# A change to a kernel

A Trainium2 kernel in raw Bass. Each change is traced through the code before it is run; then its result is given, and at the end why.

## The inputs

The reference program's inputs, by name, type and shape:

~~~text
x: float32 [100000, 64]
src: int32 [50000]
dst: int32 [50000]
edge_attr_16: float32 [50000, 16]
L0_gnn_W_l: float32 [64, 64]
L0_gnn_b_l: float32 [64]
L0_gnn_W_r: float32 [64, 64]
L0_gnn_b_r: float32 [64]
L0_gnn_W_e: float32 [16, 64]
L0_gnn_att: float32 [4, 16]
L0_gnn_bias: float32 [64]
L0_gnn_gamma: float32 [64]
L0_gnn_beta: float32 [64]
L1_gnn_W: float32 [64, 64]
L1_gnn_b: float32 [64]
~~~

## The kernel

This version passes the check below. Parts that the changes do not touch are left out, as marked.

~~~python
from contextlib import ExitStack
import concourse.bass as bass
from concourse import mybir
F32 = mybir.dt.float32
I32 = mybir.dt.int32
U32 = mybir.dt.uint32
ALU = mybir.AluOpType
ACT = mybir.ActivationFunctionType
AX_X = mybir.AxisListType.X
P = 128
N = 100000
E = 50000
D = 64
ED = 16
H = 4
C = D // H
TILES = 49
BLOCKS = -(-E // (P * TILES))
EP = BLOCKS * P * TILES
GROUP = 7
GROUPS = TILES // GROUP
ALLT = BLOCKS * TILES
CNT = D
DEN = D + 1
REC = D + 1 + H
ROW = D + 1
ROWS = 24
DVE_ROWS = 4
DVE_ROWS_X = 3
CHUNK = P * ROWS
CHUNKS = -(-N // CHUNK)
ZROWS = -(-N // (P * BLOCKS * GROUPS))
NT = P * ZROWS * BLOCKS * GROUPS
BIG = 1.0e30
SKIP = float(1 << 20)
LN_EPS = 1e-5
BN_EPS = 1e-5
SLOPE = 0.2
def build(nc, x, src, dst, ea, W_l, b_l, W_r, b_r, W_e, att, bias, gamma, beta, W2, b2, agg, x1t, out):
    ctx = ExitStack()
    with ctx:
        def sb(name, shape, dt=F32):
            return ctx.enter_context(nc.sbuf_tensor(name, shape, dt))
        def psum(name, shape):
            return ctx.enter_context(nc.psum_tensor(name, shape, F32))
        def sem(name):
            return ctx.enter_context(nc.semaphore(name))
        waits_passed = sem("waits_passed")
        def wait_alone(eng, signal, count):
            eng.wait_ge(signal, count)
            eng.sem_inc(waits_passed, 1)
        rec_flat = sb("rec", [P, ALLT * REC])
        rec = rec_flat[:, :].rearrange("p (t c) -> p t c", c=REC)
        src_i = sb("src_i", [P, ALLT + TILES], I32)
        row_i = sb("row_i", [P, ALLT], I32)
        dstg_i = sb("dstg_i", [P, ALLT + TILES], I32)
        same = sb("same", [P, ALLT])
        first = sb("first", [P, ALLT])
        pen = sb("pen", [P, 2, TILES])
        is_end = sb("is_end", [P, ALLT])
# ... lines 61 to 67 left out
        w_2 = sb("w_2", [P, 2 * D])
        block_first = sb("block_first", [1, BLOCKS], I32)
        chunk_first = sb("chunk_first", [1, CHUNKS], I32)
        blocks_f = sb("blocks_f", [1, CHUNKS])
# ... lines 72 to 81 left out
        small = [small[g % 2] for g in range(GROUPS - 1)] + [small[2]]
        pk = sb("pk", [P, 2, REC])
        pm = sb("pm", [P, 2, H])
        row_m = sb("row_m", [H, 2 * P])
        run_m = sb("run_m", [H, P + 1])
        row_v = sb("row_v", [REC, 2 * P])
        run_v = sb("run_v", [REC, P + 1])
        carry = sb("carry", [P, REC])
        statd = sb("statd", [P, ROWS, 6])
        nw = [sb(f"nw{s}", [P, 8, ROWS]) for s in range(2)]
        work = sb("work", [P, 8 * ROWS * ROW + 3 * ROWS * D])
        def pieces(sizes, at=0):
            views = []
            for n in sizes:
                views.append(work[:, at:at + n])
                at += n
            return views
# ... lines 99 to 103 left out
        edge = pieces(edge_sizes)
        zero = work[:, sum(edge_sizes):sum(edge_sizes) + ZROWS * ROW]
        dst_i, prev_i, next_i = (v.bitcast(I32) for v in pieces([ALLT] * 3))
        block_in = work[0:1, 3 * ALLT:3 * ALLT + CHUNKS * BLOCKS].rearrange("p (m k) -> p m k", k=BLOCKS)
        xg = edge[0:GROUPS]
        edge = edge[GROUPS - 3:]
        sq = edge[3].rearrange("p (t c) -> p t c", c=D)
        hn, hT = edge[4], edge[5]
        zs = edge[6].rearrange("p (t c) -> p t c", c=D)
        wide = edge[7]
        logit, rfac, ffac = (v.rearrange("p (h t) -> p h t", h=H) for v in edge[8:11])
        ffac_t, wide_d = (v.rearrange("p (t h) -> p t h", h=H) for v in edge[11:13])
        expo = edge[13].rearrange("p (j h t) -> p j h t", j=3, h=H)
        mx = edge[14].rearrange("p (h t) -> p h t", h=H)
        end_blk = edge[15]
        ps_t = psum("ps_t", [P, 1536])
        ps_z = psum("ps_z", [P, 1536])
        ps_e = psum("ps_e", [P, 512])
        ps_c = psum("ps_c", [P, 512])
        ps_o = [ps_t[0:1, 1024:1024 + D], ps_z[0:1, 1024:1024 + D]]
        def t3(ap, c):
            return ap.rearrange("p (t c) -> p t c", c=c)
        def rows_of(ap):
            return t3(ap, ROW)[:, :, 0:D]
        def over_c(ap, n):
            return ap.unsqueeze(len(ap.shape)).to_broadcast(list(ap.shape) + [n])
        def over_r(ap, n):
            return ap.unsqueeze(1).to_broadcast([ap.shape[0], n] + list(ap.shape[1:]))
# ... lines 132 to 135 left out
        chunks_known = sem("chunks_known")
        agg_zeroed = sem("agg_zeroed")
        with nc.Block() as block:
            @block.sync
            def _(sp):
                def per_edge(ap):
                    return ap.rearrange("(k p t) -> p k t", p=P, t=TILES)
                def tile3(t):
                    return t[:, 0:ALLT].rearrange("p (k t) -> p k t", t=TILES)
                sp.dma_start(tile3(dst_i), per_edge(dst[1:1 + EP])).then_inc(edges_in, 16)
                sp.dma_start(tile3(prev_i), per_edge(dst[0:EP])).then_inc(edges_in, 16)
                sp.dma_start(tile3(next_i), per_edge(dst[2:2 + EP])).then_inc(edges_in, 16)
                sp.dma_start(tile3(src_i), per_edge(src)).then_inc(edges_in, 16)
                every = dst[1:1 + EP].rearrange("(k r) -> k r", r=P * TILES)
                sp.dma_start(block_first[:, :], every[:, 0:1].rearrange("k o -> o k"),
                             allow_slow_non_contiguous=True).then_inc(edges_in, 16)
            @block.scalar
            def _(act):
                act.wait_ge(cleared, 4)
                act.dma_start(w_h[0:D, 0:D], W_l).then_inc(weights_in, 16)
                act.dma_start(w_h[0:D, D:2 * D], W_l).then_inc(weights_in, 16)
                act.dma_start(w_h[D:2 * D, D:2 * D], W_r).then_inc(weights_in, 16)
                for j in range(GROUP):
                    act.dma_start(w_ea[j * ED:(j + 1) * ED, j * 2 * D + D:(j + 1) * 2 * D], W_e).then_inc(weights_in, 16)
                k0 = GROUP * ED
                for j in range(GROUP):
                    act.dma_start(w_ea[k0:k0 + 1, j * 2 * D:j * 2 * D + D], b_l.unsqueeze(0)).then_inc(weights_in, 16)
                    act.dma_start(w_ea[k0:k0 + 1, j * 2 * D + D:(j + 1) * 2 * D], b_l.unsqueeze(0)).then_inc(weights_in, 16)
                    act.dma_start(w_ea[k0 + 1:k0 + 2, j * 2 * D + D:(j + 1) * 2 * D], b_r.unsqueeze(0)).then_inc(weights_in, 16)
                act.dma_start(w_2[0:D, 0:D], W2).then_inc(weights_in, 16)
                act.dma_start(w_2[D:2 * D, D:2 * D], W2).then_inc(weights_in, 16)
                act.dma_start(att_b[:, :], att.rearrange("h c -> (h c)").partition_broadcast(P)).then_inc(weights_in, 16)
                act.dma_start(b2_b[:, :], b2.partition_broadcast(P)).then_inc(weights_in, 16)
                act.wait_ge(weights_in, 16 * (3 + GROUP + 3 * GROUP + 4))
            @block.gpsimd
            def _(pool):
                pool.memset(ident[:, :], 0.0).then_inc(ident_zero, 1)
                pool.wait_ge(ident_zero, 1)
                pool.affine_select(out=ident[:, :], in_=ident[:, :], compare_op=ALU.not_equal, fill=1.0,
                                   base=0, pattern=[[-1, P]], channel_multiplier=1).then_inc(ident_zero, 1)
                pool.iota(chunk_first[:, :], pattern=[[-CHUNK, CHUNKS]], base=(CHUNKS - 1) * CHUNK,
                          channel_multiplier=0).then_inc(chunks_known, 1)
                pool.wait_ge(chunks_known, 1)
                pool.memset(chunk_first[:, 0:1], N - CHUNK).then_inc(chunks_known, 1)
                pool.wait_ge(ident_zero, 2)
            @block.vector
            def _(dve):
                dve.memset(zero, 0.0).then_inc(cleared, 1)
                dve.memset(w_h[:, :], 0.0).then_inc(cleared, 1)
                dve.memset(w_ea[:, :], 0.0).then_inc(cleared, 1)
                dve.memset(w_2[:, :], 0.0).then_inc(cleared, 1)
                dve.memset(ones[:, :], 1.0)
                dve.memset(eps[:, :], LN_EPS)
                dve.memset(stat_sum[:, :], 0.0)
                dve.memset(run_m[:, :], -BIG)
                dve.memset(run_v[:, :], 0.0)
                for s in range(2):
                    dve.memset(ea_in[s][:, GROUP * ED:GROUP * ED + 2], 1.0)
                dve.memset(src_i[:, ALLT:ALLT + TILES], 0)
                dve.memset(dstg_i[:, ALLT:ALLT + TILES], 0)
                dve.wait_ge(edges_in, 80)
                dve.wait_ge(chunks_known, 2)
                dve.tensor_tensor(same[:, :], dst_i[:, :], prev_i[:, :], ALU.is_equal)
                dve.tensor_tensor(is_end[:, :], dst_i[:, :], next_i[:, :], ALU.not_equal)
                dve.tensor_tensor(block_in, over_r(block_first[:, :], CHUNKS),
                                  over_c(chunk_first[:, :], BLOCKS), ALU.is_ge)
                before = t3(prev_i[:, :], TILES)[:, :, 0]
                dve.tensor_tensor(t3(first[:, :], TILES), t3(dst_i[:, :], TILES), over_c(before, TILES), ALU.is_equal)
                dve.tensor_scalar(dstg_i[:, 0:ALLT], dst_i[:, :], float(N - 1), None, ALU.min)
                dve.drain()
                dve.reduce_sum(blocks_f[:, :], block_in, AX_X)
                dve.tensor_scalar(dis_dst[:, :], is_end[:, :], -SKIP, SKIP, ALU.mult, ALU.add)
                dve.drain()
                dve.tensor_copy(blocks_needed[:, :], blocks_f[:, :])
                dve.tensor_tensor(row_i[:, :], dst_i[:, :], dis_dst[:, :], ALU.add)
                dve.drain()
        def slot_use(k, g):
            return k * (GROUPS - GROUPS // 2) + g // 2 if g % 2 == 0 else k * (GROUPS // 2) + g // 2
        def norm_sums(dve, st, out, n):
            half = D // 2
            dve.tensor_tensor(out[:, 0, 0:n], st[:, 0:n, 1], st[:, 0:n, 4], ALU.add)
            dve.tensor_tensor(out[:, 1, 0:n], st[:, 0:n, 1], st[:, 0:n, 4], ALU.subtract)
            dve.tensor_tensor(out[:, 6, 0:n], st[:, 0:n, 2], st[:, 0:n, 5], ALU.add)
            dve.drain()
            dve.tensor_tensor(out[:, 1, 0:n], out[:, 1, 0:n], out[:, 1, 0:n], ALU.mult)
            dve.drain()
            return dve.scalar_tensor_tensor(out=out[:, 2, 0:n], in0=out[:, 1, 0:n], scalar=half / 2.0,
                                            in1=out[:, 6, 0:n], op0=ALU.mult, op1=ALU.add)
        def scan_over_partitions(dve, row, run, n, op0, op1, ps):
            dve.tensor_copy(row[0:n, :], ps[0:n, 0:2 * P])
            dve.tensor_copy(run[0:n, 0:1], run[0:n, P:P + 1])
            dve.drain()
            return dve.tensor_tensor_scan(run[0:n, 1:P + 1], row[0:n, P:2 * P], row[0:n, 0:P], run[0:n, 0:1], op0, op1)
# ... lines 229 to 232 left out
        ea_turned = [sem(f"ea_turned{s}") for s in range(2)]
        var_ready = sem("var_ready")
        std_ready = sem("std_ready")
        scale_ready = sem("scale_ready")
        h_ready = sem("h_ready")
        hT_psum = sem("hT_psum")
        hT_ready = sem("hT_ready")
        ea_t_ready = sem("ea_t_ready")
        z_psum = sem("z_psum")
        z_ready = sem("z_ready")
        zs_free = sem("zs_free")
        max_rows = sem("max_rows")
        max_rows_t = sem("max_rows_t")
        max_run = sem("max_run")
        max_carry = sem("max_carry")
        expo_in = sem("expo_in")
        expo_out = sem("expo_out")
        sum_rows = sem("sum_rows")
        sum_rows_t = sem("sum_rows_t")
        sum_run = sem("sum_run")
        sum_carry = sem("sum_carry")
        o_ready = sem("o_ready")
        o_squared = sem("o_squared")
        degree_ready = sem("degree_ready")
        degree_std = sem("degree_std")
        o_blocks_made = sem("o_blocks_made")
        edges_done = sem("edges_done")
        stats_psum = sem("stats_psum")
        def over_groups(eng, group, finish_block, before):
            def one_block(k, last):
                for g in range(1, GROUPS):
                    group(k, g)
                before(k, last)
                if not last:
                    group(k + 1, 0)
                finish_block(k)
            group(0, 0)
            with eng.Fori(0, BLOCKS - 1) as k:
                one_block(k, False)
            one_block(BLOCKS - 1, True)
        def chunk_at(ap, w, m):
            start = N - CHUNK if isinstance(m, int) and m == 0 else (CHUNKS - 1 - m) * CHUNK if isinstance(m, int) \
                else (CHUNKS - 1) * CHUNK - m * CHUNK
            return ap[bass.ds(start, CHUNK), :].rearrange("(p r) c -> p (r c)", p=P)
        def over_chunks(eng, step, behind=2):
            peeled = 5
            def fixed(m):
                def at(lag):
                    c = m - lag
                    return (c, c % 2, c // 2, c % 4, c // 4) if 0 <= c < CHUNKS else None
                return at
            def looped(i, j):
                def at(lag):
                    c = j - lag
                    return (i * 4 + c, c % 2, i * 2 + c // 2, c % 4, i + c // 4)
                return at
            for m in range(peeled):
                step(fixed(m))
            assert (CHUNKS - peeled) % 4 == 0
            with eng.Fori(0, (CHUNKS - peeled) // 4) as i:
                for j in range(peeled, peeled + 4):
                    step(looped(i, j))
            for m in range(CHUNKS, CHUNKS + behind):
                step(fixed(m))
        def first_use(u):
            return isinstance(u, int) and u == 0
        def dense_sems(tag):
            return {n: [sem(f"{tag}_{n}{s}") for s in range(slots)]
                    for n, slots in (("landed", 4), ("free", 4), ("sums_landed", 2), ("sums_free", 2), ("made", 2), ("stored", 2))}
        def dense_loads(sp, q, table, w, tiles, stored_blocks):
            def load(at):
                if at(0):
                    m, s, u, s4, u4 = at(0)
                    sp.wait_ge(q["free"][s4], u4 + 1)
                    sp.dma_start(tiles[s4][:, 0:ROWS * w], chunk_at(table, w, m)).then_inc(q["landed"][s4], 16)
                    sp.wait_ge(q["sums_free"][s], u + 1)
                    sp.wait_ge(stored_blocks, sp.value_load(blocks_needed[0:1, bass.ds(m, 1)], min_val=1, max_val=BLOCKS))
                    sp.dma_start(ad[s], chunk_at(agg, ROW, m)).then_inc(q["sums_landed"][s], 16)
            over_chunks(sp, load)
        def dense_store(eng, q, table, w, chunk):
            m, s, u, _, _ = chunk
            eng.wait_ge(q["made"][s], u + 1)
            eng.dma_start(chunk_at(table, w, m), od[s][:, 0:ROWS * w]).then_inc(q["stored"][s], 16)
            if first_use(u) and s == 0:
                eng.wait_ge(q["stored"][0], 16)
        def scatter_blocks(pool, stored, stored_blocks, block_ready):
            def finished(j):
                pool.wait_ge(stored[j % 2], 16 * TILES * (j // 2 + 1))
                pool.sem_inc(stored_blocks, 1)
            for j in range(BLOCKS):
                pool.wait_ge(block_ready, j + 1)
                for t in range(TILES):
                    a = j * TILES + t
                    pool.indirect_dma_start(
                        agg, bass.IndirectOffsetOnAxis(ap=row_i[:, a:a + 1].bitcast(U32), axis=0),
                        rec[:, a, 0:ROW], None, bounds_check=N - 1, oob_is_err=False).then_inc(stored[j % 2], 16)
                    if j and t == 2:
                        finished(j - 1)
            finished(BLOCKS - 1)
        def row_stats(dve, tile, w, s):
            for r in range(ROWS):
                dve.bn_stats(statd[:, r, :], tile[:, r * w:r * w + D])
            dve.drain()
            return norm_sums(dve, statd, nw[s], ROWS)
        def normalize_rows(act, tile, w, s, rows):
            for r in rows:
                last = act.activation(hd[s][:, r * D:(r + 1) * D], tile[:, r * w:r * w + D], ACT.Relu,
                                      bias=nw[s][:, 5, r:r + 1], scale=nw[s][:, 4, r:r + 1])
            return last
        def scale_rows(dve, tile, w, s, rows):
            for r in range(rows):
                dve.tensor_scalar(hd[s][:, r * D:(r + 1) * D], tile[:, r * w:r * w + D],
                                  nw[s][:, 4, r:r + 1], nw[s][:, 5, r:r + 1], ALU.mult, ALU.add)
        bn_var = sem("bn_var")
        bn_std = sem("bn_std")
        bn_row = sem("bn_row")
        bn_psum = sem("bn_psum")
        o_stored = [sem(f"o_stored{j}") for j in range(2)]
        o_blocks = sem("o_blocks")
        x1_o = sem("x1_o")
        vecs_in = sem("vecs_in")
        vecs_copied = sem("vecs_copied")
        x1_sum = sem("x1_sum")
        x1_scale = sem("x1_scale")
        x1_h = sem("x1_h")
        x1_h_own = sem("x1_h_own")
        x1_var = sem("x1_var")
        x1_std = sem("x1_std")
        x1_gelu = sem("x1_gelu")
        q = dense_sems("x1")
        z = [ps_t, ps_z]
        oa = sT
        with nc.Block() as block:
            @block.sync
            def _(sp):
                ea_r = ea.rearrange("(k p t) c -> k p (t c)", p=P, t=TILES)
                with sp.Fori(0, BLOCKS) as k:
                    for g in range(GROUPS):
                        s, use = g % 2, slot_use(k, g)
                        sp.wait_ge(ea_turned[s], use + 1)
                        sp.dma_start(ea_in[s][:, 0:GROUP * ED],
                                     ea_r[bass.ds(k, 1), :, g * GROUP * ED:(g + 1) * GROUP * ED]
                                     .rearrange("k p c -> p (k c)")).then_inc(ea_landed[s], 16)
                        sp.dma_start(agg[bass.ds((k * GROUPS + g) * (P * ZROWS), P * ZROWS), :]
                                     .rearrange("(p r) c -> p (r c)", p=P), zero).then_inc(agg_zeroed, 16)
                for j, v in enumerate((bias, gamma, beta)):
                    sp.dma_start(vecs[:, j, :], v.unsqueeze(0)).then_inc(vecs_in, 16)
                sp.wait_ge(edges_done, 1)
                dense_loads(sp, q, x, D, xd, o_blocks)
            @block.gpsimd
            def _(pool):
                with pool.Fori(0, BLOCKS) as k:
                    for g in range(GROUPS):
                        s = g
                        wait_alone(pool, idx_staged, k * GROUPS + (g + 1))
                        wait_alone(pool, xg_free[g], k + 1)
                        for t in range(GROUP):
                            for side in range(2):
                                a = (2 * t + side) * D
                                i = side * GROUP + t
                                pool.indirect_dma_start(
                                    xg[s][:, a:a + D], None, x,
                                    bass.IndirectOffsetOnAxis(ap=idx_stage[s][:, i:i + 1].bitcast(U32), axis=0),
                                    bounds_check=N - 1, oob_is_err=False).then_inc(gathered[s], 16)
                pool.wait_ge(agg_zeroed, 16 * BLOCKS * GROUPS)
                scatter_blocks(pool, o_stored, o_blocks, o_blocks_made)
            @block.scalar
            def _(act):
                def normalize(k, g):
                    s, n = g, k * GROUPS + (g + 1)
                    act.wait_ge(var_ready, n)
                    act.activation(small[g][:, 3, :], small[g][:, 2, :], ACT.Sqrt, bias=eps[:, :],
                                   scale=1.0 / D).then_inc(std_ready, 1)
                    act.wait_ge(scale_ready, n)
                    act.wait_ge(hT_psum, n)
                    for r in range(2 * GROUP):
                        last = act.activation(hn[:, r * D:(r + 1) * D], xg[s][:, r * D:(r + 1) * D], ACT.Relu,
                                              bias=small[g][:, 5, r:r + 1], scale=small[g][:, 4, r:r + 1])
                    last.then_inc(h_ready, 1)
                    act.drain().then_inc(xg_free[s], 1)
                def take_z(k, g):
                    n = k * GROUPS + (g + 1)
                    wait_alone(act, z_psum, n)
                    z = t3(ps_z[:, 0:GROUP * 2 * D], 2 * D)
                    act.activation(rec[:, bass.ds(k * TILES + g * GROUP, GROUP), 0:D], z[:, :, 0:D], ACT.Copy)
                    act.wait_ge(zs_free, n)
                    act.activation(zs, z[:, :, D:2 * D], ACT.Copy).then_inc(z_ready, 1)
                def take_turned(k, g):
                    s, use, n = g % 2, slot_use(k, g), k * GROUPS + (g + 1)
                    act.wait_ge(ea_turned[s], use + 2)
                    act.activation(ea_t[:, :], ps_e[0:GROUP * ED + 2, 0:P], ACT.Copy).then_inc(ea_t_ready, 1)
                    act.wait_ge(hT_psum, n + 1)
                    act.activation(hT, ps_t[:, 0:GROUP * P], ACT.Copy).then_inc(hT_ready, 1)
                def group(k, g):
                    normalize(k, g)
                    if g:
                        take_z(k, g - 1)
                    take_turned(k, g)
                def finish_block(k):
                    act.wait_ge(expo_in, k + 1)
                    act.activation(expo, expo, ACT.Exp).then_inc(expo_out, 1)
                    act.wait_ge(degree_ready, k + 1)
                    act.activation(pen[:, 0, :], pen[:, 1, :], ACT.Sqrt).then_inc(degree_std, 1)
                    wait_alone(act, o_ready, k + 1)
                    act.activation(t3(wide, D), rec[:, bass.ds(k * TILES, TILES), 0:D], ACT.Square).then_inc(o_squared, 1)
                over_groups(act, group, finish_block, lambda k, last: take_z(k, GROUPS - 1))
                act.wait_ge(bn_var, 1)
                act.activation(bn[:, 4, :], bn[:, 1, :], ACT.Sqrt, bias=eps[0:1, :], scale=1.0).then_inc(bn_std, 1)
                def step(at):
                    if at(1):
                        m, s, _, s4, _ = at(1)
                        act.wait_ge(x1_scale, m + 1)
                        normalize_rows(act, xd[s4], D, s, range(DVE_ROWS_X, ROWS // 2))
                    if at(2):
                        m, s, u, _, _ = at(2)
                        act.wait_ge(x1_sum, m + 1)
                        if not first_use(u):
                            act.wait_ge(q["stored"][s], u * 16)
                        act.activation(rows_of(od[s]), t3(z[s][:, :], D), ACT.Gelu).then_inc(x1_gelu, 1)
                    if at(1):
                        m, s, _, s4, _ = at(1)
                        normalize_rows(act, xd[s4], D, s, range(ROWS // 2, ROWS)).then_inc(x1_h, 1)
                    if at(0):
                        m, s, _, _, _ = at(0)
                        act.wait_ge(x1_var, m + 1)
                        act.activation(nw[s][:, 3, 0:ROWS], nw[s][:, 2, 0:ROWS], ACT.Sqrt, bias=eps[:, :],
                                       scale=1.0 / D).then_inc(x1_std, 1)
                    if at(3):
                        dense_store(act, q, x1t, ROW, at(3))
                over_chunks(act, step, 3)
                for s in range(2):
                    act.wait_ge(q["stored"][s], 16 * ((CHUNKS + 1 - s) // 2))
            @block.tensor
            def _(pe):
                for s in range(2):
                    pe.sem_inc(ea_turned[s], 1)
                pe.sem_inc(hT_psum, 1)
                pe.sem_inc(stats_psum, 1)
                def group(k, g):
                    s, use, n = g % 2, slot_use(k, g), k * GROUPS + (g + 1)
                    pe.wait_ge(ea_landed[s], (use + 1) * 16)
                    pe.transpose(ps_e[0:GROUP * ED + 2, 0:P], ea_in[s][:, :], ident[:, :]).then_inc(ea_turned[s], 1)
                    pe.wait_ge(h_ready, n)
                    for t in range(GROUP):
                        last = pe.transpose(ps_t[:, t * P:(t + 1) * P], hn[:, t * P:(t + 1) * P], ident[:, :])
                    last.then_inc(hT_psum, 1)
                    pe.wait_ge(ea_t_ready, n)
                    pe.wait_ge(z_ready, n)
                    for a, b in ((0, 4), (4, GROUP)):
                        pe.matmul(ps_z[:, a * P:b * P], ea_t[:, :], w_ea[:, a * P:b * P], start=True, stop=False,
                                  skip_group_check=True)
                    pe.wait_ge(hT_ready, n)
                    for t in range(GROUP):
                        last = pe.matmul(ps_z[:, t * P:(t + 1) * P], hT[:, t * P:(t + 1) * P], w_h[:, :],
                                         start=False, stop=True, skip_group_check=True)
                    last.then_inc(z_psum, 1)
                def finish_block(k):
                    wait_alone(pe, max_rows, k + 1)
                    for j in range(2):
                        last = pe.transpose(ps_c[0:H, j * P:(j + 1) * P], pm[:, j, :], ident[:, :])
                    last.then_inc(max_rows_t, 1)
                    wait_alone(pe, max_run, k + 1)
                    pe.transpose(ps_e[:, 0:H], run_m[:, 0:P], ident[0:H, 0:H]).then_inc(max_carry, 1)
                    wait_alone(pe, sum_rows, k + 1)
                    for j in range(2):
                        last = pe.transpose(ps_c[0:REC, j * P:(j + 1) * P], pk[:, j, :], ident[:, :])
                    last.then_inc(sum_rows_t, 1)
                    wait_alone(pe, sum_run, k + 1)
                    pe.transpose(ps_e[:, 0:REC], run_v[:, 0:P], ident[0:REC, 0:REC]).then_inc(sum_carry, 1)
                    pe.wait_ge(o_squared, k + 1)
                    for j in range(2):
                        for t in range(TILES):
                            rhs = rec[:, bass.ds(k * TILES + t, 1), 0:D].rearrange("p t c -> p (t c)") if j == 0 else \
                                wide[:, t * D:(t + 1) * D]
                            last = pe.matmul(ps_o[j], end_blk[:, t:t + 1], rhs,
                                             start=(t == 0), stop=(t == TILES - 1))
                    last.then_inc(stats_psum, 1)
                over_groups(pe, group, finish_block, lambda k, last: None)
                pe.wait_ge(bn_row, 1)
                pe.matmul(ps_c[:, 0:2 * D], ones[:, :], bn_ab[:, :, :].rearrange("p j c -> p (j c)"),
                          start=True, stop=True).then_inc(bn_psum, 1)
                pe.wait_ge(vecs_copied, 1)
                def step(at):
                    if at(0):
                        m, s, u, _, _ = at(0)
                        if not first_use(u):
                            pe.wait_ge(x1_gelu, m - 1)
                        for j in range(ROWS * D // 512):
                            pe.matmul(z[s][:, j * 512:(j + 1) * 512], ones[:, :], b_rows[:, :], start=True, stop=False)
                        pe.wait_ge(x1_o, m + 1)
                        for j in range(ROWS * D // 512):
                            pe.matmul(z[s][:, j * 512:(j + 1) * 512], ident[:, :], oa[:, j * 512:(j + 1) * 512],
                                      start=False, stop=False)
                        pe.wait_ge(x1_h, m + 1)
                        pe.wait_ge(x1_h_own, m + 1)
                        for j in range(ROWS * D // 512):
                            last = pe.matmul(z[s][:, j * 512:(j + 1) * 512], ident[:, :], hd[s][:, j * 512:(j + 1) * 512],
                                             start=False, stop=True)
                        last.then_inc(x1_sum, 1)
                over_chunks(pe, step)
            @block.vector
            def _(dve):
                def stage_indices(k, g):
                    a = k * TILES + g * GROUP
                    dve.tensor_copy(idx_stage[g][:, 0:GROUP], src_i[:, bass.ds(a, GROUP)])
                    dve.tensor_copy(idx_stage[g][:, GROUP:2 * GROUP], dstg_i[:, bass.ds(a, GROUP)]).then_inc(idx_staged, 1)
                def layer_norm(k, g):
                    s, n = g, k * GROUPS + (g + 1)
# ... lines 541 to 551 left out
                def logits(k, g):
                    n = k * GROUPS + (g + 1)
                    dve.wait_ge(z_ready, n + 1)
                    dve.scalar_tensor_tensor(out=sq[:, 0:GROUP, :], in0=zs, scalar=SLOPE, in1=zs,
                                             op0=ALU.mult, op1=ALU.max)
                    dve.drain().then_inc(zs_free, 1)
                    dve.tensor_tensor(sq[:, GROUP:2 * GROUP, :], sq[:, 0:GROUP, :], over_r(att_b[:, :], GROUP), ALU.mult)
                    dve.drain()
                    dve.reduce_sum(logit[:, :, g * GROUP:(g + 1) * GROUP].rearrange("p h t -> p t h"),
                                   sq[:, GROUP:2 * GROUP, :].rearrange("p t (h c) -> p t h c", h=H), AX_X)
                    dve.drain()
# ... lines 563 to 567 left out
                def add_stats(k):
                    dve.wait_ge(stats_psum, k + 1)
                    for j in range(2):
                        part = stat_sum[:, j * D:(j + 1) * D]
                        dve.tensor_tensor(part, part, ps_o[j], ALU.add)
                def group(k, g):
                    if g == 1:
                        layer_norm(k, 1)
                    if 0 < g < GROUPS - 1:
                        layer_norm(k, g + 1)
                    if g:
                        logits(k, g - 1)
                def before_next(k, last):
                    if not last:
                        layer_norm(k + 1, 0)
                    logits(k, GROUPS - 1)
                def finish_block(k):
                    blk = bass.ds(k * TILES, TILES)
                    add_stats(k)
                    dve.tensor_scalar(pen[:, 0, :], same[:, blk], -1.0, BIG, ALU.add, ALU.mult)
# ... lines 588 to 598 left out
                    dve.wait_ge(max_carry, k + 1)
                    dve.tensor_copy(mx[:, :, 0], ps_e[:, 0:H])
                    dve.drain()
                    came = over_c(mx[:, :, 0], TILES)
# ... lines 603 to 610 left out
                    dve.drain()
                    dve.tensor_scalar(expo, expo, 0.0, None, ALU.min).then_inc(expo_in, 1)
                    dve.wait_ge(expo_out, k + 1)
                    dve.tensor_tensor(rfac[:, :, :], expo[:, 0, :, :], over_r(same[:, blk], H), ALU.mult)
                    dve.tensor_tensor(ffac[:, :, :], expo[:, 1, :, :], over_r(first[:, blk], H), ALU.mult)
                    ex_t = expo[:, 2, :, :].rearrange("p h t -> p t h")
                    heads = rec[:, blk, 0:D].rearrange("p t (h c) -> p t h c", h=H)
                    dve.tensor_tensor(heads, heads, over_c(ex_t, C), ALU.mult)
                    dve.tensor_copy(rec[:, blk, DEN:DEN + H], ex_t)
                    dve.tensor_scalar(rec[:, blk, CNT], same[:, blk], 0.0, 1.0, ALU.mult, ALU.add)
                    dve.tensor_copy(end_blk[:, :], is_end[:, blk])
                    dve.drain()
                    for c in range(REC):
                        decay = same[:, blk] if c == CNT else rfac[:, c // C if c < D else c - DEN, :]
                        col = rec[:, blk, c]
                        dve.tensor_tensor_scan(col, decay, col, 0.0, ALU.mult, ALU.add)
                    dve.drain()
                    at_end = bass.ds(k * TILES + TILES - 1, 1)
                    dve.tensor_copy(pk[:, 0, :], rec[:, at_end, :].rearrange("p t c -> p (t c)"))
                    last = ffac[:, :, TILES - 1]
                    dve.tensor_copy(pk[:, 1, 0:D].rearrange("p (h c) -> p h c", h=H), over_c(last, C))
                    dve.tensor_copy(pk[:, 1, DEN:DEN + H], last)
                    dve.tensor_copy(pk[:, 1, CNT:CNT + 1], first[:, at_end])
                    dve.tensor_copy(ffac_t[:, :, :], ffac[:, :, :].rearrange("p h t -> p t h"))
                    dve.drain().then_inc(sum_rows, 1)
                    dve.wait_ge(sum_rows_t, k + 1)
                    scan_over_partitions(dve, row_v, run_v, REC, ALU.mult, ALU.add, ps_c).then_inc(sum_run, 1)
                    dve.wait_ge(sum_carry, k + 1)
                    dve.tensor_copy(carry[:, :], ps_e[:, 0:REC])
                    dve.drain()
                    w4 = wide.rearrange("p (t h c) -> p t h c", h=H, c=C)
                    dve.tensor_tensor(w4, over_c(ffac_t[:, :, :], C),
                                      over_r(carry[:, 0:D].rearrange("p (h c) -> p h c", h=H), TILES), ALU.mult)
                    dve.tensor_tensor(wide_d[:, :, :], ffac_t[:, :, :], over_r(carry[:, DEN:DEN + H], TILES), ALU.mult)
                    dve.scalar_tensor_tensor(out=rec[:, blk, CNT], in0=first[:, blk], scalar=carry[:, CNT:CNT + 1],
                                             in1=rec[:, blk, CNT], op0=ALU.mult, op1=ALU.add)
                    dve.drain()
                    dve.tensor_scalar(pen[:, 1, :], rec[:, blk, CNT], 1.0, None, ALU.add).then_inc(degree_ready, 1)
                    dve.tensor_tensor(rec[:, blk, 0:D], rec[:, blk, 0:D], t3(wide, D), ALU.add)
                    dve.scalar_tensor_tensor(out=wide_d[:, :, :], in0=wide_d[:, :, :], scalar=1e-16,
                                             in1=rec[:, blk, DEN:DEN + H], op0=ALU.add, op1=ALU.add)
                    dve.drain()
                    dve.reciprocal(wide_d[:, :, :], wide_d[:, :, :])
                    dve.drain()
                    dve.tensor_tensor(heads, heads, over_c(wide_d[:, :, :], C), ALU.mult).then_inc(o_ready, 1)
                    dve.wait_ge(degree_std, k + 1)
                    dve.reciprocal(dis_dst[:, blk], pen[:, 0, :])
                    dve.drain()
                    dve.tensor_scalar(rec[:, blk, CNT], dis_dst[:, blk], -1.0, None, ALU.add)
                    dve.drain().then_inc(o_blocks_made, 1)
                for j in range(2):
                    dve.memset(ps_o[j], 0.0)
                dve.drain()
                layer_norm(0, 0)
                over_groups(dve, group, finish_block, before_next)
                add_stats(BLOCKS)
                dve.drain().then_inc(edges_done, 1)
                mean, var, sq_m, rstd = (bn[:, j, :] for j in range(4))
                dve.tensor_scalar(mean, stat_sum[:, 0:D], 1.0 / N, None, ALU.mult)
                dve.drain()
                dve.tensor_tensor(sq_m, mean, mean, ALU.mult)
# ... lines 672 to 690 left out
                def sums(chunk):
                    m, s, _, s4, u4 = chunk
                    dve.wait_ge(q["landed"][s4], (u4 + 1) * 16)
                    row_stats(dve, xd[s4], D, s).then_inc(x1_var, 1)
                def scale_shift(chunk):
                    m, s, u, s4, u4 = chunk
                    scale, shift = nw[s][:, 4, 0:ROWS], nw[s][:, 5, 0:ROWS]
                    if not first_use(u):
                        dve.wait_ge(x1_h, m - 1)
                    dve.wait_ge(x1_std, m + 1)
# ... lines 701 to 704 left out
                    dve.drain().then_inc(x1_scale, 1)
                    if not first_use(u):
                        dve.wait_ge(x1_sum, m - 1)
                    scale_rows(dve, xd[s4], D, s, DVE_ROWS_X)
                    dve.drain()
                    own = hd[s][:, 0:DVE_ROWS_X * D]
                    dve.tensor_scalar(own, own, 0.0, None, ALU.max).then_inc(x1_h_own, 1)
                def scale_o(chunk):
                    m, s, u, _, _ = chunk
                    dve.wait_ge(q["sums_landed"][s], (u + 1) * 16)
                    if not (isinstance(m, int) and m == 0):
                        dve.wait_ge(x1_sum, m)
                    dve.tensor_tensor(t3(oa, D), rows_of(ad[s]), over_r(bn_b[:, :], ROWS), ALU.mult).then_inc(x1_o, 1)
                    dve.tensor_scalar(nw[s][:, 7, 0:ROWS], t3(ad[s], ROW)[:, :, CNT], 1.0, None, ALU.add)
                    dve.drain().then_inc(q["sums_free"][s], 1)
                def add_x(chunk):
                    m, s, u, s4, _ = chunk
                    dve.wait_ge(x1_gelu, m + 1)
                    dve.tensor_copy(t3(od[s], ROW)[:, :, D], nw[s][:, 7, 0:ROWS])
                    dve.tensor_tensor(rows_of(od[s]), t3(xd[s4][:, 0:ROWS * D], D), rows_of(od[s]), ALU.add)
                    dve.drain().then_inc(q["made"][s], 1)
                    dve.drain().then_inc(q["free"][s4], 1)
                def step(at):
                    if at(1):
                        scale_shift(at(1))
                    if at(3):
                        add_x(at(3))
                    if at(1):
                        scale_o(at(1))
                    if at(0):
                        sums(at(0))
# ... lines 736 to 763 left out
        f = dense_sems("out")
        with nc.Block() as block:
            @block.sync
            def _(sp):
                sp.wait_ge(m_blocks_made, BLOCKS)
                dense_loads(sp, f, x1t, ROW, xd, m_blocks)
            @block.gpsimd
            def _(pool):
                with pool.Fori(0, BLOCKS) as k:
                    for g in range(GROUPS):
                        s = g
                        wait_alone(pool, idx2_staged, k * GROUPS + (g + 1))
                        wait_alone(pool, x1g_free[g], k + 1)
                        for t in range(GROUP):
                            pool.indirect_dma_start(
                                xg[s][:, t * ROW:(t + 1) * ROW], None, x1t,
                                bass.IndirectOffsetOnAxis(ap=idx_stage[s][:, t:t + 1].bitcast(U32), axis=0),
                                bounds_check=N - 1, oob_is_err=False).then_inc(gathered2[s], 16)
                scatter_blocks(pool, m_stored, m_blocks, m_blocks_made)
            @block.scalar
            def _(act):
                with act.Fori(0, BLOCKS) as k:
                    for g in range(GROUPS):
                        s, n = g, k * GROUPS + (g + 1)
                        act.wait_ge(var2_ready, n)
                        act.activation(small[g][:, 3, 0:GROUP], small[g][:, 2, 0:GROUP], ACT.Sqrt, bias=eps[:, :],
                                       scale=1.0 / D).then_inc(std2_ready, 1)
                        wait_alone(act, scale2_ready, n)
                        for r in range(GROUP):
                            last = act.activation(rec[:, bass.ds(k * TILES + (g * GROUP + r), 1), 0:D]
                                                  .rearrange("p t c -> p (t c)"), xg[s][:, r * ROW:r * ROW + D], ACT.Relu,
                                                  bias=small[g][:, 5, r:r + 1], scale=small[g][:, 4, r:r + 1])
                        last.then_inc(h2_ready, 1)
                        act.drain().then_inc(x1g_free[s], 1)
                def step(at):
                    if at(0):
                        m, s, u, s4, _ = at(0)
                        act.wait_ge(out_var, m + 1)
                        act.activation(nw[s][:, 3, 0:ROWS], nw[s][:, 2, 0:ROWS], ACT.Sqrt, bias=eps[:, :],
                                       scale=1.0 / D).then_inc(out_std, 1)
                        act.wait_ge(out_scale, m + 1)
                        if not first_use(u):
                            act.wait_ge(s_psum, m - 1)
                        normalize_rows(act, xd[s4], ROW, s, range(DVE_ROWS, ROWS // 2))
                    if at(1):
                        m = at(1)[0]
                        act.wait_ge(s_psum, m + 1)
                        act.activation(sT, ps_t[:, :], ACT.Copy).then_inc(sT_ready, 1)
                    if at(0):
                        m, s, u, s4, _ = at(0)
                        normalize_rows(act, xd[s4], ROW, s, range(ROWS // 2, ROWS)).then_inc(out_h, 1)
                    if at(2):
                        dense_store(act, f, out, D, at(2))
                over_chunks(act, step)
                for s in range(2):
                    act.wait_ge(f["stored"][s], 16 * ((CHUNKS + 1 - s) // 2))
            @block.tensor
            def _(pe):
                with pe.Fori(0, BLOCKS) as k:
                    wait_alone(pe, rows2, k + 1)
                    for j in range(2):
                        last = pe.transpose(ps_c[0:D, j * P:(j + 1) * P], pk[:, j, 0:D], ident[:, :])
                    last.then_inc(rows2_t, 1)
                    wait_alone(pe, run2, k + 1)
                    pe.transpose(ps_e[:, 0:D], run_v[0:D, 0:P], ident[0:D, 0:D]).then_inc(carry2, 1)
                def step(at):
                    if at(0):
                        m, s, _, _, _ = at(0)
                        wait_alone(pe, out_s, m + 1)
                        for j in range(ROWS // 2):
                            last = pe.transpose(ps_t[:, j * P:(j + 1) * P], hd[s][:, j * P:(j + 1) * P], ident[:, :])
                        last.then_inc(s_psum, 1)
                        pe.wait_ge(y_taken, m + 1)
                        pe.wait_ge(sT_ready, m + 1)
                        for j in range(ROWS // 2):
                            last = pe.matmul(ps_z[:, j * P:(j + 1) * P], sT[:, j * P:(j + 1) * P], w_2[:, :],
                                             start=True, stop=True)
                        last.then_inc(y_psum, 1)
                over_chunks(pe, step)
            @block.vector
            def _(dve):
                dve.memset(run_v[:, :], 0.0)
                for g in range(GROUPS):
                    dve.sem_inc(x1g_free[g], 1)
                    dve.tensor_copy(idx_stage[g][:, 0:GROUP], src_i[:, g * GROUP:(g + 1) * GROUP]).then_inc(idx2_staged, 1)
                with dve.Fori(0, BLOCKS) as k:
                    blk = bass.ds(k * TILES, TILES)
                    for g in range(GROUPS):
                        s, n = g, k * GROUPS + (g + 1)
                        dve.wait_ge(gathered2[g], (k + 1) * (GROUP * 16))
                        dve.tensor_copy(idx_stage[g][:, 0:GROUP], src_i[:, bass.ds((k + 1) * TILES + g * GROUP, GROUP)])\
                            .then_inc(idx2_staged, 1)
                        for r in range(GROUP):
# ... lines 857 to 868 left out
                    for c in range(D):
                        col = rec[:, blk, c]
                        dve.tensor_tensor_scan(col, same[:, blk], col, 0.0, ALU.mult, ALU.add)
                    dve.drain()
# ... lines 873 to 888 left out
                def sums(chunk):
                    m, s, _, s4, u4 = chunk
                    dve.wait_ge(f["landed"][s4], (u4 + 1) * 16)
                    row_stats(dve, xd[s4], ROW, s).then_inc(out_var, 1)
# ... lines 893 to 908 left out
                def add_sum(chunk):
                    m, s, u, s4, _ = chunk
                    dve.wait_ge(f["sums_landed"][s], (u + 1) * 16)
                    dve.wait_ge(out_h, m + 1)
                    dve.scalar_tensor_tensor(out=t3(hd[s], D), in0=t3(hd[s], D), scalar=0.0, in1=rows_of(ad[s]),
                                             op0=ALU.max, op1=ALU.add).then_inc(out_s, 1)
                    dve.drain().then_inc(f["sums_free"][s], 1)
                def add_bias(chunk):
                    m, s, u, s4, _ = chunk
                    if not first_use(u):
                        dve.wait_ge(f["stored"][s], u * 16)
                    dve.tensor_tensor(t3(od[s][:, 0:ROWS * D], D), rows_of(xd[s4]), over_r(b2_b[:, :], ROWS), ALU.add)
                    dve.drain().then_inc(f["free"][s4], 1)
                def finish(chunk):
                    m, s, _, _, _ = chunk
                    dve.wait_ge(y_psum, m + 1)
                    dve.tensor_tensor(od[s][:, 0:ROWS * D], od[s][:, 0:ROWS * D], ps_z[:, :], ALU.add)\
                        .then_inc(f["made"][s], 1)
                    dve.drain().then_inc(y_taken, 1)
                def step(at):
                    if at(0):
                        sums(at(0))
                        scale_shift(at(0))
                    if at(1):
                        add_sum(at(1))
                    if at(2):
                        finish(at(2))
                    if at(1):
                        add_bias(at(1))
# ... lines 938 to 943 left out
_INS = ["x", "src", "dst", "edge_attr_16", "L0_gnn_W_l", "L0_gnn_b_l", "L0_gnn_W_r", "L0_gnn_b_r", "L0_gnn_W_e",
        "L0_gnn_att", "L0_gnn_bias", "L0_gnn_gamma", "L0_gnn_beta", "L1_gnn_W", "L1_gnn_b"]
def kernel(**inputs):
# ... lines 947 to 956 left out
    aps = [nc.dram_tensor(f"in_{n}", arrays[n].shape, mybir.dt.from_np(arrays[n].dtype), kind="ExternalInput").ap()
           for n in _INS]
    agg = nc.dram_tensor("agg", (NT, ROW), F32, kind="Internal").ap()
    x1t = nc.dram_tensor("x1t", (N, ROW), F32, kind="Internal").ap()
    out = nc.dram_tensor("out_x", (N, D), F32, kind="ExternalOutput").ap()
# ... lines 962 to 965 left out
~~~

## The check

Each version is built for the chip and then run in the instruction-level simulator with its race detector on. The run must end, and the outputs must be finite and agree with the reference within bounds. A version can fail by a data race, a semaphore race, a deadlock, NaN or inf, wrong values, a read of memory that it has not written, or a refusal by the build. The simulator fills memory that was never written with NaN and refuses most reads of bytes that still belong to an earlier tile.

## Change 1, to the kernel above

~~~diff
--- before.py
+++ after.py
@@ -26,11 +26,12 @@
 ROW = D + 1
 ROWS = 24
 DVE_ROWS = 4
-DVE_ROWS_X = 3
+DVE_ROWS_X = 5
 CHUNK = P * ROWS
 CHUNKS = -(-N // CHUNK)
-ZROWS = -(-N // (P * BLOCKS * GROUPS))
-NT = P * ZROWS * BLOCKS * GROUPS
+STAT_STEP = -(-2 * TILES // (GROUPS - 1))
+ZROWS = -(-N // (P * (BLOCKS - 1) * GROUPS))
+NT = P * ZROWS * (BLOCKS - 1) * GROUPS
 BIG = 1.0e30
 SKIP = float(1 << 20)
 LN_EPS = 1e-5
@@ -257,8 +258,9 @@
         degree_std = sem("degree_std")
         o_blocks_made = sem("o_blocks_made")
         edges_done = sem("edges_done")
+        carry_taken = sem("carry_taken")
         stats_psum = sem("stats_psum")
-        def over_groups(eng, group, finish_block, before):
+        def over_groups(eng, group, finish_block, before, peeled=0):
             def one_block(k, last):
                 for g in range(1, GROUPS):
                     group(k, g)
@@ -267,8 +269,10 @@
                     group(k + 1, 0)
                 finish_block(k)
             group(0, 0)
-            with eng.Fori(0, BLOCKS - 1) as k:
+            for k in range(peeled):
                 one_block(k, False)
+            with eng.Fori(0, BLOCKS - 1 - peeled) as k:
+                one_block(k + peeled if peeled else k, False)
             one_block(BLOCKS - 1, True)
         def chunk_at(ap, w, m):
             start = N - CHUNK if isinstance(m, int) and m == 0 else (CHUNKS - 1 - m) * CHUNK if isinstance(m, int) \
@@ -366,15 +370,19 @@
             @block.sync
             def _(sp):
                 ea_r = ea.rearrange("(k p t) c -> k p (t c)", p=P, t=TILES)
-                with sp.Fori(0, BLOCKS) as k:
+                def loads(k, last):
                     for g in range(GROUPS):
                         s, use = g % 2, slot_use(k, g)
                         sp.wait_ge(ea_turned[s], use + 1)
                         sp.dma_start(ea_in[s][:, 0:GROUP * ED],
                                      ea_r[bass.ds(k, 1), :, g * GROUP * ED:(g + 1) * GROUP * ED]
                                      .rearrange("k p c -> p (k c)")).then_inc(ea_landed[s], 16)
-                        sp.dma_start(agg[bass.ds((k * GROUPS + g) * (P * ZROWS), P * ZROWS), :]
-                                     .rearrange("(p r) c -> p (r c)", p=P), zero).then_inc(agg_zeroed, 16)
+                        if not last:
+                            sp.dma_start(agg[bass.ds((k * GROUPS + g) * (P * ZROWS), P * ZROWS), :]
+                                         .rearrange("(p r) c -> p (r c)", p=P), zero).then_inc(agg_zeroed, 16)
+                with sp.Fori(0, BLOCKS - 1) as k:
+                    loads(k, False)
+                loads(BLOCKS - 1, True)
                 for j, v in enumerate((bias, gamma, beta)):
                     sp.dma_start(vecs[:, j, :], v.unsqueeze(0)).then_inc(vecs_in, 16)
                 sp.wait_ge(edges_done, 1)
@@ -394,7 +402,7 @@
                                     xg[s][:, a:a + D], None, x,
                                     bass.IndirectOffsetOnAxis(ap=idx_stage[s][:, i:i + 1].bitcast(U32), axis=0),
                                     bounds_check=N - 1, oob_is_err=False).then_inc(gathered[s], 16)
-                pool.wait_ge(agg_zeroed, 16 * BLOCKS * GROUPS)
+                pool.wait_ge(agg_zeroed, 16 * (BLOCKS - 1) * GROUPS)
                 scatter_blocks(pool, o_stored, o_blocks, o_blocks_made)
             @block.scalar
             def _(act):
@@ -470,6 +478,8 @@
                 pe.sem_inc(stats_psum, 1)
                 def group(k, g):
                     s, use, n = g % 2, slot_use(k, g), k * GROUPS + (g + 1)
+                    if g == 1 and not (isinstance(k, int) and k == 0):
+                        wait_alone(pe, carry_taken, k)
                     pe.wait_ge(ea_landed[s], (use + 1) * 16)
                     pe.transpose(ps_e[0:GROUP * ED + 2, 0:P], ea_in[s][:, :], ident[:, :]).then_inc(ea_turned[s], 1)
                     pe.wait_ge(h_ready, n)
@@ -486,6 +496,18 @@
                         last = pe.matmul(ps_z[:, t * P:(t + 1) * P], hT[:, t * P:(t + 1) * P], w_h[:, :],
                                          start=False, stop=True, skip_group_check=True)
                     last.then_inc(z_psum, 1)
+                    if g and not (isinstance(k, int) and k == 0):
+                        node_sums(k - 1, (g - 1) * STAT_STEP, min(g * STAT_STEP, 2 * TILES))
+                def node_sums(k, a, b):
+                    if a == 0:
+                        pe.wait_ge(o_squared, k + 1)
+                    for i in range(a, b):
+                        j, t = divmod(i, TILES)
+                        rhs = rec[:, bass.ds(k * TILES + t, 1), 0:D].rearrange("p t c -> p (t c)") if j == 0 else \
+                            wide[:, t * D:(t + 1) * D]
+                        last = pe.matmul(ps_o[j], end_blk[:, t:t + 1], rhs, start=(t == 0), stop=(t == TILES - 1))
+                    if b == 2 * TILES:
+                        last.then_inc(stats_psum, 1)
                 def finish_block(k):
                     wait_alone(pe, max_rows, k + 1)
                     for j in range(2):
@@ -499,15 +521,8 @@
                     last.then_inc(sum_rows_t, 1)
                     wait_alone(pe, sum_run, k + 1)
                     pe.transpose(ps_e[:, 0:REC], run_v[:, 0:P], ident[0:REC, 0:REC]).then_inc(sum_carry, 1)
-                    pe.wait_ge(o_squared, k + 1)
-                    for j in range(2):
-                        for t in range(TILES):
-                            rhs = rec[:, bass.ds(k * TILES + t, 1), 0:D].rearrange("p t c -> p (t c)") if j == 0 else \
-                                wide[:, t * D:(t + 1) * D]
-                            last = pe.matmul(ps_o[j], end_blk[:, t:t + 1], rhs,
-                                             start=(t == 0), stop=(t == TILES - 1))
-                    last.then_inc(stats_psum, 1)
-                over_groups(pe, group, finish_block, lambda k, last: None)
+                over_groups(pe, group, finish_block, lambda k, last: None, peeled=1)
+                node_sums(BLOCKS - 1, 0, 2 * TILES)
                 pe.wait_ge(bn_row, 1)
                 pe.matmul(ps_c[:, 0:2 * D], ones[:, :], bn_ab[:, :, :].rearrange("p j c -> p (j c)"),
                           start=True, stop=True).then_inc(bn_psum, 1)
@@ -636,7 +651,7 @@
                     dve.wait_ge(sum_rows_t, k + 1)
                     scan_over_partitions(dve, row_v, run_v, REC, ALU.mult, ALU.add, ps_c).then_inc(sum_run, 1)
                     dve.wait_ge(sum_carry, k + 1)
-                    dve.tensor_copy(carry[:, :], ps_e[:, 0:REC])
+                    dve.tensor_copy(carry[:, :], ps_e[:, 0:REC]).then_inc(carry_taken, 1)
                     dve.drain()
                     w4 = wide.rearrange("p (t h c) -> p t h c", h=H, c=C)
                     dve.tensor_tensor(w4, over_c(ffac_t[:, :, :], C),
~~~

### Trace

1. The hunks, in order:
- Constants: `DVE_ROWS_X` goes 3→5. `STAT_STEP` is new. `ZROWS` and `NT` now use `BLOCKS - 1`, which touches `zero`, `agg` and the zeroing DMAs.
- New semaphore `carry_taken`. `over_groups` gains `peeled`.
- SP: `loads(k, last)`, a loop of `BLOCKS - 1` trips and then a last call without zeroing.
- Pool: the `agg_zeroed` target changes.
- PE `group`: a wait on `carry_taken` at g==1, and `node_sums(k - 1, ...)` after `z_psum`. It touches `ps_o`, `end_blk`, `rec`, `wide` and `stats_psum`.
- PE `finish_block`: the `o_squared` wait and 98 matmuls leave. One full `node_sums` runs after the loop.
- DVE: the `carry` copy increments `carry_taken`.

2. Constants. P*TILES = 6272, so BLOCKS = ceil(50000/6272) = 8. Old ZROWS = ceil(100000/7168) = 14 and NT = 14*7168 = 100352. New ZROWS = ceil(100000/6272) = 16 and NT = 16*6272 = 100352, unchanged. The zeroing slices start at (k*7+g)*2048 for k 0..6, the last at 48*2048 = 98304 and ending at 100352, so all of `agg` is covered. Each slice is `[128, 16*65]`, which matches `zero` at 1040 columns.

3. Does `zero` still fit in `work`? `work` has 8*24*65 + 3*24*64 = 17088 columns. `edge_sizes` is left out, but the views imply about: seven `xg` of 896, `sq`, `hn` and `hT` of 896 each, `zs` 448, `wide` 3136, five of 196, `expo` 588, `mx` 200, `end_blk` 49. The sum is 14361. Adding 1040 gives 15401, below 17088 by 1687. The total is implied rather than printed, yet the slack is wide. `dve.memset(zero, 0.0)` writes the whole enlarged view in the first Block.

4. Can later users of `work` overwrite `zero` while its DMAs still read? The likely dense layout (left out) puts `hd[1]` there. Chunk 1 is scaled only after DVE's `scale_o` of chunk 0, which waits `sums_landed[0]`. That load waits `stored_blocks`, which Pool raises only after `pool.wait_ge(agg_zeroed, 16 * (BLOCKS - 1) * GROUPS)`. The DMAs give 7*7*16 = 784, and the wait is 16*7*7 = 784, the full total. The Trainium skill's DMA page says only the full count means all data landed, and this wait takes exactly that.

5. SP's tail: `loads(7, True)` uses an integer k. `slot_use(7, g)` gives 7*4+g//2 for even g and 7*3+g//2 for odd g, which follow k=6 (24..27 and 18..20). `bass.ds(7, 1)` keeps the k dimension for the rearrange. Each `ea_in` load still waits `ea_turned`, so that handshake is untouched.

6. Peeling on PE. Trips: group(0,0); one_block(0) with integers; `Fori(0, 6)` giving k+1 = 1..6; one_block(7, True). Block 0 skips both new branches through `isinstance(k, int) and k == 0`. In the loop k is an expression, so both branches run for 1..6. At k=7, an integer not 0, they run as well. Expressions with subtraction already serve in `wait_ge(x1_gelu, m - 1)`, and dynamic `rec` slices were already matmul operands.

7. Slicing of the sums. STAT_STEP = ceil(98/6) = 17. g=1 does 0..16, g=2 17..33, g=3 34..50, g=4 51..67, g=5 68..84, g=6 85..97, since min(102, 98) = 98. `divmod(i, 49)` starts j=0 at i=0 and stops it at 48; j=1 starts at 49 and stops at 97. `b == 2 * TILES` holds only at g=6, so there is one increment per block.

8. Does interleaving break the open accumulation in `ps_o`? `ps_o[0]` is `ps_t[0:1, 1024:1088]`, in the third 2 KiB bank of `ps_t`. The group transposes fill columns 0..895, the first two banks. `ps_z` is alike: its matmuls end at 896. The PSUM page of the Trainium skill says `first_mm` clears only the bank of its output, so neither `start=True` of the other work reaches the open sums. The ACT reads `ps_t[:, 0:GROUP * P]` and `ps_z[:, 0:GROUP*2*D]` also stay off the third bank.

9. DVE against PE on `ps_o`. `stats_psum` starts at 1; node_sums(k-1) raises it to k+1 during group(k,6). `add_stats(k)` waits k+1 and reads block k-1's sum; at k=0 it reads the memset zeros. `add_stats(8)` waits 9 = 1 + 8, met by the tail `node_sums(BLOCKS - 1, 0, 2 * TILES)`. Can PE overwrite before the read? node_sums(k) begins with `pe.wait_ge(o_squared, k + 1)`; ACT posts that after `o_ready` k+1, which DVE posts after `add_stats(k)` in the same `finish_block`. The read is therefore closed off.

10. The sums now read `end_blk`, `wide` and `rec` of block k-1 during block k. Who rewrites them? `end_blk` and `wide` are written in DVE's finish_block(k), whose first act is `add_stats(k)`, waiting for the last matmul of node_sums(k-1). Lines 588 to 598 and 603 to 610 of that function are left out, but they follow this wait. ACT's Square into `wide` follows `o_ready` k+1. `take_z(k, g)` writes rec tiles of block k, disjoint from block k-1. Pool's scatter only reads rec.

11. What did the removed `o_squared` wait in finish_block guard? After it PE reaches group(k+1,1), whose first write is the transpose into `ps_e`, while DVE may be copying `carry` from `ps_e[:, 0:REC]`. Now `wait_alone(pe, carry_taken, k)` stands before that transpose. DVE's copy for block k-1 raises it to k, and the increment is on the copy itself, so completion is signalled. For k=1 (loop trip 0) it waits 1; for k=7 it waits 7. The only increment source is DVE.

12. Other things PE might run ahead of: `ps_t` in group(k+1,1) waits `h_ready`, which ACT gives after its own finish_block(k). `ps_c` is next written after `max_rows` k+2, while DVE's `row_v` copy precedes `sum_run`. The earlier `mx` read of `ps_e` precedes `sum_rows`, which PE waits before its second `ps_e` transpose.

13. Deadlock? PE at group(k,1) waits `carry_taken` k; DVE reaches that in finish_block(k-1) after `sum_carry`, already issued by PE. PE's wait for `o_squared` k comes after `z_psum`; ACT has Square of block k-1 ahead of normalize(k,1). DVE's `add_stats(k)` needs PE's group(k,6), which needs `z_ready` and `h_ready` of groups that DVE served in `before_next` or earlier. `logits(k, 6)` needs take_z(k,6) on ACT, fed by the `z_psum` that PE raises before the last slice. No cycle forms.

14. At the end, `edges_done` follows `add_stats(8)`, so the `xd` loads come after PE has read `wide`. PE itself issues the tail sums before `bn_row`, and no DVE step before `add_stats(8)` needs anything later from PE.

15. `DVE_ROWS_X = 5`: DVE takes rows 0..4, with the clamp over `0:DVE_ROWS_X * D`; ACT takes `range(5, 12)` and 12..23. All 24 rows are covered once, and PE waits both `x1_h` and `x1_h_own`. DVE's rewrite waits `x1_sum` m-1. ACT's first part on chunk m had its previous step wait `x1_sum` for chunk m-2. The split moves no unguarded write.

16. Weighing: no fault was found. The riskiest new access is PE's early transpose into `ps_e` at group(k,1), closed by `wait_alone(pe, carry_taken, k)`; next is the late read of `wide`, closed by `add_stats(k)`. What remains open is the unseen `edge_sizes` and the handling of the interleaved groups. The forecast is that the version passes.

Verdict before the run: it passes the check (chance of passing: 88 in 100).

### Result

The version passed the check.

## Why change 1 passed

A near version failed with a data race:

~~~text
PsumBankConflict: PSUM bank conflict (core 0): DVE READ(ps_e) and the earlier PE WRITE(ps_e) both use PSUM bank 6, partitions 0-31, and nothing orders them: the earlier instruction is PE instruction #143 and engine DVE is only synchronized with PE instructions through #142.
Prior Instruction I-3131 :  PE Matmult wait:S[ea_landed1]>=R[PE_tmp_3128] out=[dt.float32@ps_e_set:[[512, 114], [1, 128]]] in=[dt.float32@ident_set:[[128, 128], [1, 128]], dt.float32@ea_in1_set:[[114, 128], [1, 114]]] start_tensor_calc=True stop_tensor_calc=True is_transpose=True tile_size=(128, 128) tile_position=(0, 0)  update:S[ea_turned1]++1
[cut]
~~~

From that version to this one:

~~~diff
--- before.py
+++ after.py
@@ -259,4 +259,5 @@
         o_blocks_made = sem("o_blocks_made")
         edges_done = sem("edges_done")
+        carry_taken = sem("carry_taken")
         stats_psum = sem("stats_psum")
         def over_groups(eng, group, finish_block, before, peeled=0):
@@ -478,4 +479,6 @@
                 def group(k, g):
                     s, use, n = g % 2, slot_use(k, g), k * GROUPS + (g + 1)
+                    if g == 1 and not (isinstance(k, int) and k == 0):
+                        wait_alone(pe, carry_taken, k)
                     pe.wait_ge(ea_landed[s], (use + 1) * 16)
                     pe.transpose(ps_e[0:GROUP * ED + 2, 0:P], ea_in[s][:, :], ident[:, :]).then_inc(ea_turned[s], 1)
@@ -649,5 +652,5 @@
                     scan_over_partitions(dve, row_v, run_v, REC, ALU.mult, ALU.add, ps_c).then_inc(sum_run, 1)
                     dve.wait_ge(sum_carry, k + 1)
-                    dve.tensor_copy(carry[:, :], ps_e[:, 0:REC])
+                    dve.tensor_copy(carry[:, :], ps_e[:, 0:REC]).then_inc(carry_taken, 1)
                     dve.drain()
                     w4 = wide.rearrange("p (t h c) -> p t h c", h=H, c=C)
~~~

The easiest place to break was `ps_e`. PE's last write there in `finish_block(k)` is the `run_v` transpose, which DVE then reads with `dve.tensor_copy(carry[:, :], ps_e[:, 0:REC])`.

The old kernel kept PE inside `finish_block` at `pe.wait_ge(o_squared, k + 1)`. ACT raises `o_squared` only after `o_ready`, which DVE posts after that copy, so the wait also covered the read of `ps_e`. The change moves this wait into `node_sums`, behind the next block's `ps_e` transpose in `group(k, 1)`.

The near version had nothing in its place. Its message shows a PE transpose waiting on `ea_landed1`, so an odd group, unordered with `DVE READ(ps_e)` in bank 6: DVE had synchronized with PE through #142, and the write was #143. The message does not print the reader; PE's #142 is the `run_v` transpose that DVE waits for through `sum_carry`, so the reader is the `carry` copy.

Now the copy itself increments `carry_taken`, and PE waits for count `k` before that transpose. Block k-1's copy supplies the k-th increment, so the read has completed.

The deciding rule is in the message and in the Trainium skill's PSUM page: two engines on one bank and quadrant must be ordered. The page adds that the chip raises an error without stalling; the chip was not run.

The trace in hindsight. The forecast was right. Step 11 decided it: it found what the removed `o_squared` wait guarded and closed it with `carry_taken`, counting 1 for k=1 and 7 for k=7. Recounted: 49 zeroing DMAs give 784, five slices of 17 and one of 13 sum to 98, and `add_stats(8)` waits 9 = 1 + 8.

Steps 3 and 4 rest on the left-out `edge_sizes` and dense layout; the total 15401 of 17088 is inferred. The pass settles, for this check, the doubts of step 16 over the space and over the handling of interleaved groups.

To carry over. When a wait is moved later on an engine so that work can be deferred, list every buffer it guarded indirectly, such as a PSUM bank that another engine still reads, and check that each next write there is still ordered after that read's completion.
